# A change to a kernel

A Trainium2 kernel in raw Bass. Each change is traced through the code before it is run; then its result is given, and at the end why.

## The inputs

From the reference program:

~~~python
kernel_name = 'mk_seq_preln_d2_jaxref_r8_461a20'
~~~

The reference program's inputs, by name, type and shape:

~~~text
L0_attn_resid_pre: float32 [2, 1024, 256]
L0_attn_Wq: float32 [2048, 256]
L0_attn_Wk: float32 [2048, 256]
L0_attn_Wv: float32 [2048, 256]
L0_attn_Wo: float32 [256, 2048]
L0_ffn_w_gate_up: float32 [2048, 256]
L0_ffn_w_proj: float32 [256, 1024]
L1_attn_in_proj_weight: float32 [1024, 256]
L1_attn_conv1d_weight: float32 [512, 4]
L1_attn_x_proj_weight: float32 [160, 512]
L1_attn_dt_proj_weight: float32 [512, 128]
L1_attn_dt_proj_bias: float32 [512]
L1_attn_A_log: float32 [512, 16]
L1_attn_D: float32 [512]
L1_attn_out_proj_weight: float32 [256, 512]
L1_ffn_w_gate: float32 [256, 1024]
L1_ffn_w_up: float32 [256, 1024]
L1_ffn_w_down: float32 [1024, 256]
~~~

## The kernel

This version passes the check below. Parts that the changes do not touch are left out, as marked.

~~~python
import math
from contextlib import ExitStack
import numpy as np
import concourse.bass as bass
from concourse import mybir
F32 = mybir.dt.float32
F32R = mybir.dt.float32r
BF16 = mybir.dt.bfloat16
ACT = mybir.ActivationFunctionType
ALU = mybir.AluOpType
AX_X = mybir.AxisListType.X
P = 128
BANK = 512
B, S, D = 2, 1024, 256
KD = D // P
TILES = S // P
H, DH = 16, 128
PAIRS = H // 2
F = 4 * D
KF = F // P
GROUP = 64
DI, DN, DR, DC = 512, 16, 128, 4
DT = DI // P
CLIP = 1024.0
MASKED = -1.0e32
LN_EPS = 1e-5
# ... lines 27 to 33 stand in the diff
        def sem(name):
            return ctx.enter_context(nc.semaphore(name))
        def dram(name, shape, dt):
            return nc.dram_tensor(name, shape, dt).ap()
        def place(stack, name, shape, dt=F32):
            return stack.enter_context(nc.sbuf_tensor(name, shape, dt))
        x = place(ctx, "x", [P, B * TILES, D])
        ident = place(ctx, "ident", [P, P])
        ident_bf = place(ctx, "ident_bf", [P, P], BF16)
        half_neg = place(ctx, "half_neg", [P, TILES])
        stats = place(ctx, "stats", [P, TILES, 6])
        mv = place(ctx, "mv", [P, TILES, 2])
        rstd = place(ctx, "rstd", [P, TILES])
        negA = place(ctx, "negA", [P, DN * DT])
        vecs = place(ctx, "vecs", [P, DT * (DC + 2)])
        conv_w = vecs[:, 0:DT * DC]
        dt_bias = vecs[:, DT * DC:DT * (DC + 1)]
        skip_d = vecs[:, DT * (DC + 1):DT * (DC + 2)]
# ... lines 52 to 57 stand in the diff
        mem = ExitStack()
        q_raw = place(mem, "q_raw", [P, NQ])
        q_bf = place(mem, "q_bf", [P, NQ], BF16)
# ... lines 61 to 66 left out
        q_T = place(mem, "q_T", [P, NQ])
        alog = place(mem, "alog", [P, DN * DT])
        mem.close()
# ... lines 70 to 93 stand in the diff
        dn_hi = place(mem, "dn_hi", [P, KF, D], F32R)
        dn_lo = place(mem, "dn_lo", [P, KF, D], F32R)
        f_xn = place(mem, "f_xn", [P, 2, D])
        f_xh = place(mem, "f_xh", [P, 2, D], F32R)
        f_xl = place(mem, "f_xl", [P, 2, D], F32R)
        f_sg = place(mem, "f_sg", [P, 2, BANK])
# ... lines 100 to 118 left out
        mem = ExitStack()
# ... lines 120 to 159 left out
        post_mem.close()
        mem.close()
        m_xn = m_y[:, 0:2, :].rearrange("p a n -> p (a n)").rearrange("p (t d) -> p t d", d=D)
        ends = {e: sem(f"{e}_phases") for e in ("sp", "pe", "act", "dve", "pool")}
        seen = sem("seen")
        x_in_s, const_in = sem("x_in"), sem("const_in")
        q_in, q_step, q_mul, q_act, q_tp, q_ev, q_out = (sem(n) for n in (
            "q_in", "q_step", "q_mul", "q_act", "q_transposed", "q_evacuated", "q_stored"))
        pool_const = sem("pool_const")
# ... lines 169 to 179 stand in the diff
                "fw_in", "fw_hi", "fw_lo", "f_stat", "f_mv", "f_eps", "f_rstd", "f_xn", "f_xt_full", "f_xt_hi",
                "f_xt_lo", "f_gu_full", "f_silu", "f_h_done", "f_sumsq", "f_meansq", "f_inv", "f_abs",
                "f_step", "f_sparse", "f_ht_full", "f_ht_hi", "f_ht_lo", "f_dn_full", "f_res", "out_stored"))
        (mw_in, mw_hi, mw_lo, m_pad, m_in_full, m_in_read, m_tap, m_conv, m_silu, m_xc_hi, m_xc_lo, m_xd_full,
         m_xd_read, m_xd_lo, m_bc_out, m_dt_full, m_dt_act, m_sp, m_pre, bc_in0, bc_in1, da_done,
         db_done, scan_done, hc_done, y_added, hc_dve, yz_done, y_hi, y_lo, m_o_full, m_o_added) = (
            sem(n) for n in (
                "mw_in", "mw_hi", "mw_lo", "m_pad", "m_in_full", "m_in_read", "m_tap", "m_conv", "m_silu",
                "m_xc_hi", "m_xc_lo", "m_xd_full", "m_xd_read", "m_xd_lo", "m_bc_out", "m_dt_full", "m_dt_act",
# ... lines 189 to 194 stand in the diff
            for other in ends:
                if other != me:
                    eng.wait_ge(ends[other], number)
        def passes(exact_weights=False):
            return ((0, 0), (1, 0)) if exact_weights else ((0, 0), (0, 1), (1, 0))
        def s_bank(n):
            return 2 * (n % 2)
# ... lines 202 to 205 left out
        def _(sp):
            for b in range(B):
                sp.dma_start(x[:, b * TILES:(b + 1) * TILES, :],
                             x_in[b].rearrange("(t p) d -> p t d", p=P)).then_inc(x_in_s, 16)
            sp.dma_start(q_raw[:, 0:KD * 2 * F], wgu0_in).then_inc(q_in, 16)
            sp.dma_start(q_raw[:, KD * 2 * F:NQ], wp0_in).then_inc(q_in, 16)
            sp.dma_start(alog[:, :], alog_in).then_inc(const_in, 16)
            sp.dma_start(vecs[:, :], vec_in).then_inc(const_in, 16)
            sp.wait_ge(q_ev, 12)
            sp.dma_start(wgu0_q, q_T[:, 0:KD * 2 * F]).then_inc(q_out, 16)
            sp.dma_start(wp0_q, q_T[:, KD * 2 * F:NQ]).then_inc(q_out, 16)
            sp.wait_ge(q_out, 32)
            sp.wait_ge(x_in_s, 32)
            sp.wait_ge(const_in, 32)
            phase_end(sp, "sp", PH_QUANT)
            for b in range(B):
                first = PAIRS * b
# ... lines 223 to 238 stand in the diff
            sp.wait_ge(fw_in, 32)
            phase_end(sp, "sp", PH_F0)
            for b in range(B):
                sp.dma_start(m_wraw[:, :], win_in).then_inc(mw_in, 16)
                at = 0
                for n, (src, cols) in enumerate(((wx_in, DT * (DR + 2 * DN)), (wdt_in, DI), (wout_in, DT * D))):
# ... lines 245 to 247 left out
                    sp.dma_start(m_wraw[:, at:at + cols] if at + cols <= 2 * KD * DI else m_delta[:, 0, 0:cols],
# ... lines 249 to 272 left out
            with sp.Fori(0, B * TILES // 2) as it:
                sp.wait_ge(f_res, (it + B * TILES // 2) * 2 + 2 + 2)
                sp.sem_inc(seen, 1)
                sp.dma_start(out[bass.ds(it * 2 * P, 2 * P), :].rearrange("(t p) d -> p t d", p=P),
                             x[:, bass.ds(it * 2, 2), :]).then_inc(out_s, 16)
            sp.wait_ge(out_s, 16 * (B * TILES // 2))
        def pe_norm(pe, n, xn, LN=None):
            for half in range(2):
                for k in range(KD):
                    for t in range(4):
                        if k == 0:
                            pe.wait_ge(n_xn, TILES * n + 4 * half + t + 1)
# ... lines 285 to 316 stand in the diff
            n = (qt + 1) * P
            if n <= P:
                return 0, n, [(0, 2 * P)]
            if n <= BANK:
                return 0, n, [(0, n)]
# ... lines 322 to 348 stand in the diff
                idx = first + j
                r0 = max(0, j - 4 * g)
                pe.wait_ge(pt_read, p * 24 + (idx + 1))
                for r in range(r0, 4):
# ... lines 353 to 359 stand in the diff
                r0 = max(0, j - 4 * g)
                pe.wait_ge(pt_read, p * 24 + (idx + 1 + 2))
                if j == 0:
                    pe.wait_ge(z_read, p * 4 + (2 * u + g + 1))
                    pe.wait_ge(v_read, p * 2 + 2)
                mm = nc.tensor.matmul(ps[:, 6 + g, r0 * P:BANK], v_sb[:, j, u * DH:(u + 1) * DH],
# ... lines 366 to 397 stand in the diff
                    mm = nc.tensor.matmul(cols, z_sb[:, h, t * P:(t + 1) * P], wo_sb[:, h, :],
                                          start=(h == 0), stop=(h == H - 1))
                mm.then_inc(o_full, 1)
        def pe_ffn(pe, kind, n_bodies):
            first = kind * n_bodies
            exact = kind == 0
            def xt(p):
                for j in range(2):
                    pe.wait_ge(f_xn_s, p * 2 + (j + 1))
                    for k in range(KD):
                        mm = nc.tensor.transpose(ps[:, 4, j * D + k * P:j * D + (k + 1) * P],
                                                 f_xn[:, j, k * P:(k + 1) * P], ident[:, :])
                    mm.then_inc(f_xt, 1)
            def gate_up(p, j):
                pe.wait_ge(f_xt_lo, p + 1)
                for c in range(2):
                    s = 2 * j + c
                    pe.wait_ge(f_hd, p * 4 + (s + 1))
                    for half in range(2):
                        seq = [(a, w, k) for a, w in passes(exact) for k in range(KD)]
                        for i, (a, w, k) in enumerate(seq):
                            mm = nc.tensor.matmul(ps[:, 2 * (s % 2) + half, :],
# ... lines 420 to 423 left out
            def down(p, j):
                for q in range(2):
# ... lines 426 to 430 left out
                    for i in range(4):
                        blk = 4 * q + i
                        mm = nc.tensor.transpose(ps[:, 5 + q, i * P:(i + 1) * P],
# ... lines 434 to 437 left out
                seq = [(a, w, k) for a, w in passes(exact) for k in range(KF)]
                for i, (a, w, k) in enumerate(seq):
                    mm = nc.tensor.matmul(ps[:, 7, j * D:(j + 1) * D], (f_hh, f_hl)[a][:, j, k * P:(k + 1) * P],
# ... lines 441 to 456 left out
        def pe_mamba_pre(pe, b):
            for e in range(2 * DT):
                for c in range(2):
# ... lines 460 to 462 left out
                    seq = [(a, w, k) for a, w in passes() for k in range(KD)]
# ... lines 464 to 481 left out
            for e in range(DT):
# ... lines 483 to 485 left out
                for c in range(2):
                    if e == 0:
                        pe.wait_ge(m_xd_lo, 2 * b + c + 1)
                    for i, (a, w) in enumerate(passes()):
                        mm = nc.tensor.matmul(ps[:, (4 + 2 * e + c) % 8, :], (wdt_hi, wdt_lo)[w][:, e * P:(e + 1) * P],
# ... lines 491 to 493 left out
        def pe_mamba_post(pe, b):
            pe.wait_ge(y_lo, DT * (b + 1))
            for t in range(TILES):
                cols = ps[:, t, 0:D]
                seq = [(a, w, k) for a, w in passes() for k in range(DT)]
                for i, (a, w, k) in enumerate(seq):
                    mm = nc.tensor.matmul(cols, (m_yh, m_yl)[a][:, k, t * P:(t + 1) * P],
# ... lines 501 to 503 left out
        def _(pe):
            pe.wait_ge(q_step, 8)
            pe.wait_ge(pool_const, 4)
            for n in range(12):
                if n >= 8:
                    pe.wait_ge(q_ev, n - 7)
                bank = ps[:, n % 8, :].bitcast(BF16)
                for i in range(4):
# ... lines 512 to 517 left out
                    mm = nc.tensor.transpose(bank[:, i * P:(i + 1) * P], q_abs[:, off:off + P], ident_bf[:, :])
# ... lines 519 to 537 left out
            pe_ffn(pe, 1, B * TILES // 2)
        def act_norm(act, n, hi):
            for half in range(2):
                for k in range(KD):
                    act.wait_ge(n_tp, 4 * n + 2 * half + k + 1)
                    nc.scalar.activation(hi[:, k, half * BANK:(half + 1) * BANK], ps[:, 2 * half + k, :],
# ... lines 544 to 556 stand in the diff
                act.wait_ge(v_full, p * 2 + (m + 1))
                act.wait_ge(pv_done, p * 24 + 3)
                nc.scalar.activation(v_sb[:, 4 * m:4 * m + 4, :].rearrange("p t n -> p (t n)"),
# ... lines 560 to 616 stand in the diff
        def act_ffn(act, kind, n_bodies):
            first = kind * n_bodies
            def xt_hi(p):
                act.wait_ge(f_xt, p * 2 + 2)
                nc.scalar.activation(f_xh[:, :, :].rearrange("p j d -> p (j d)"), ps[:, 4, :],
                                     ACT.Copy).then_inc(f_xt_hi, 1)
            def silu(p, s):
                act.wait_ge(f_gu, p * 4 + (s + 1))
                nc.scalar.activation(f_sg[:, s % 2, :], ps[:, 2 * (s % 2), :], ACT.Silu).then_inc(f_silu, 1)
# ... lines 626 to 657 left out
        def mamba_weights():
            flat3 = "p k n -> p (k n)"
# ... lines 660 to 668 left out
        def act_mamba_pre(act, b):
            act.wait_ge(m_pad, b + 1)
            for e in range(2 * DT):
                for c in range(2):
                    act.wait_ge(m_in_full, 16 * b + 2 * e + c + 1)
                    bank = ps[:, (2 * e + c) % 8, :]
# ... lines 675 to 720 left out
        def _(act):
# ... lines 722 to 752 left out
        def dve_norm(dve, n, b, xn, lo, hi):
# ... lines 754 to 762 left out
            for half in range(2):
                for k in range(KD):
                    dve.wait_ge(n_hi, 4 * n + 2 * half + k + 1)
                    cols = slice(half * BANK, (half + 1) * BANK)
                    nc.vector.tensor_tensor(lo[:, k, cols], ps[:, 2 * half + k, :], hi[:, k, cols].bitcast(F32),
                                            ALU.subtract).then_inc(n_lo, 1)
        def dve_attention(dve, b):
            first = PAIRS * b
            def head_bias(p, u):
                if not isinstance(p, int) or p != first:
                    dve.wait_ge(masked, (p - 1) * 16 + (8 * u + 8))
                nc.vector.tensor_scalar(bias[:, u, :], ramp[:, :], slopes[:, bass.ds((p - first) * 2 + u, 1)],
                                        None, ALU.mult).then_inc(bias_ready, 1)
            def qk(p, m):
                dve.wait_ge(hi_done, p * 4 + (m + 1))
                src = ps[:, s_bank(m):s_bank(m) + 2, :].rearrange("p a n -> p (a n)")
                if m % 2 == 0:
                    nc.vector.scalar_tensor_tensor(qk_lo[:, m, :], src, SCALE, qk_hi[:, m, :].bitcast(F32),
                                                   ALU.mult, ALU.subtract).then_inc(s_read, 1)
# ... lines 782 to 829 stand in the diff
        def dve_residual(dve, b, full, added):
            for t in range(TILES):
                dve.wait_ge(full, TILES * b + t + 1)
                nc.vector.tensor_tensor(x[:, b * TILES + t, :], ps[:, t, 0:D],
                                        x[:, b * TILES + t, :], ALU.add).then_inc(added, 1)
        def dve_ffn(dve, kind, n_bodies):
            first = kind * n_bodies
            def norm(p):
                for j in range(2):
                    row = x[:, bass.ds((p - first) * 2 + j, 1), :].rearrange("p o d -> p (o d)")
                    nc.vector.bn_stats(stats[:, j, :], row).then_inc(f_stat, 1)
                for j in range(2):
                    dve.wait_ge(f_stat, p * 2 + (j + 1))
                    dve.sem_inc(seen, 1)
                    nc.vector.bn_aggr(mv[:, j, :], stats[:, j, :]).then_inc(f_mv, 1)
                for j in range(2):
                    row = x[:, bass.ds((p - first) * 2 + j, 1), :].rearrange("p o d -> p (o d)")
                    dve.wait_ge(f_rstd, p + 1)
                    nc.vector.tensor_scalar(f_xn[:, j, :], row, mv[:, j, 0:1], rstd[:, j:j + 1],
                                            ALU.subtract, ALU.mult).then_inc(f_xn_s, 1)
# ... lines 850 to 1009 left out
        def _(dve):
# ... lines 1011 to 1063 left out
            dve_ffn(dve, 1, B * TILES // 2)
        def pool_norm(pool, n):
            pool.wait_ge(n_mv, TILES * (n + 1))
            nc.gpsimd.tensor_scalar(rstd[:, :], mv[:, :, 1], LN_EPS, None, ALU.add).then_inc(n_eps, 1)
            pool.wait_ge(n_eps, n + 1)
# ... lines 1069 to 1098 stand in the diff
        def pool_ffn(pool, kind, n_bodies):
            first = kind * n_bodies
            def norm(p):
                pool.wait_ge(f_mv, p * 2 + 2)
                pool.sem_inc(seen, 1)
                nc.gpsimd.tensor_scalar(rstd[:, 0:2], mv[:, 0:2, 1], LN_EPS, None, ALU.add).then_inc(f_eps, 1)
                pool.wait_ge(f_eps, p + 1)
                nc.gpsimd.tensor_tensor(rstd[:, 0:2], rstd[:, 0:2], half_neg[:, 0:2], ALU.pow).then_inc(f_rstd, 1)
            def body(p, last):
                if kind == 0:
                    for j in range(2):
                        pool.wait_ge(f_ss, p * 2 + (j + 1))
                        pool.wait_ge(f_res, p * 2 + (j + 1))
                        pool.sem_inc(seen, 1)
                        nc.gpsimd.tensor_scalar(f_inv[:, j:j + 1], f_ssq[:, j:j + 1], 1.0 / F, RMS_EPS,
                                                ALU.mult, ALU.add).then_inc(f_ssp, 1)
# ... lines 1115 to 1123 left out
        def pool_mamba_scan(pool, b):
            with pool.Fori(0, DN // 2) as it:
                for v in range(2):
                    for e in range(DT - 1):
# ... lines 1128 to 1133 left out
                        nc.gpsimd.tensor_tensor(m_y[:, e, :], m_y[:, e, :], m_h[:, e, :],
                                                ALU.add).then_inc(y_added, 1)
        @block.gpsimd
        def _(pool):
            nc.gpsimd.memset(ident[:, :], 0.0).then_inc(pool_const, 1)
            nc.gpsimd.memset(ident_bf[:, :], 0.0).then_inc(pool_const, 1)
            pool.wait_ge(pool_const, 2)
            for m in (ident, ident_bf):
                nc.gpsimd.affine_select(out=m[:, :], in_=m[:, :], compare_op=ALU.not_equal, fill=1.0, base=0,
                                        pattern=[[-1, P]], channel_multiplier=1).then_inc(pool_const, 1)
            nc.gpsimd.memset(half_neg[:, :], -0.5).then_inc(pool_const, 1)
# ... lines 1145 to 1150 stand in the diff
                if b == 0:
                    nc.gpsimd.iota(ramp[:, :], [[1, S]], base=-(S - P), channel_multiplier=0,
                                   allow_small_or_imprecise_dtypes=True).then_inc(pool_const, 1)
                    pool.wait_ge(pool_const, 6)
                    nc.gpsimd.affine_select(out=ramp[:, :], in_=ramp[:, :], compare_op=ALU.is_ge, fill=MASKED,
                                            base=S - P, pattern=[[-1, S]], channel_multiplier=1)\
                        .then_inc(pool_const, 1)
                phase_end(pool, "pool", LN_A[b])
                pool_attention(pool, b)
                phase_end(pool, "pool", LN_A[b] + 1)
                phase_end(pool, "pool", LN_A[b] + 2)
            pool_ffn(pool, 0, B * TILES // 2)
            phase_end(pool, "pool", PH_F0)
# ... lines 1164 to 1170 left out
            pool_ffn(pool, 1, B * TILES // 2)
# ... lines 1172 to 1174 left out
def kernel(L0_attn_resid_pre, L0_attn_Wq, L0_attn_Wk, L0_attn_Wv, L0_attn_Wo, L0_ffn_w_gate_up, L0_ffn_w_proj,
# ... lines 1176 to 1180 left out
    def rows(w):
        w = np.asarray(w)
        return w.reshape(-1, P, w.shape[1]).transpose(1, 0, 2).reshape(P, -1)
# ... lines 1184 to 1195 stand in the diff
        "win_in": rows(np.asarray(L1_attn_in_proj_weight).T),
        "wx_in": rows(np.asarray(L1_attn_x_proj_weight).T),
        "wdt_in": rows(np.asarray(L1_attn_dt_proj_weight).T),
        "wout_in": rows(np.asarray(L1_attn_out_proj_weight).T),
        "vec_in": np.concatenate([channels(L1_attn_conv1d_weight), channels(L1_attn_dt_proj_bias),
                                  channels(L1_attn_D)], axis=1),
        "alog_in": np.asarray(L1_attn_A_log).reshape(DT, P, DN).transpose(1, 2, 0).reshape(P, DN * DT),
        "wgu1_in": rows(np.concatenate([np.asarray(L1_ffn_w_gate), np.asarray(L1_ffn_w_up)], axis=1)),
# ... lines 1204 to 1213 left out
~~~

## The check

Each version is built for the chip and then run in the instruction-level simulator with its race detector on. The run must end, and the outputs must be finite and agree with the reference within bounds. A version can fail by a data race, a semaphore race, a deadlock, NaN or inf, wrong values, a read of memory that it has not written, or a refusal by the build. The simulator fills memory that was never written with NaN and refuses most reads of bytes that still belong to an earlier tile.

## Change 1, to the kernel above

~~~diff
--- before.py
+++ after.py
@@ -27,7 +27,7 @@
 RMS_EPS = float(np.finfo(np.float32).eps)
 SCALE = 1.0 / math.sqrt(DH)
 BIG = 3.0e38
-def program(nc, x_in, slopes_in, wqkv_in, wo_in, wgu0_in, wp0_in, win_in, wx_in, wdt_in,
+def program(nc, x_in, slopes_in, wqk_in, wv_in, wo_in, wgu0_in, wp0_in, win_in, wx_in, wdt_in,
             wout_in, vec_in, alog_in, wgu1_in, wdn1_in, out):
     ctx = ExitStack()
     with ctx:
@@ -52,6 +52,7 @@
         ps = ctx.enter_context(nc.psum_tensor("ps", [P, 8, BANK], F32))
         wgu0_q = dram("wgu0_q", (P, KD * 2 * F), F32)
         wp0_q = dram("wp0_q", (P, KF * D), F32)
+        z_dram = dram("z_dram", (P, H * S), F32)
         bc_dram = dram("bc_dram", (B * 2 * DN, S), F32)
         NQ = KD * 2 * F + KF * D
         NG = NQ // GROUP
@@ -70,24 +71,32 @@
         mem = ExitStack()
         a_xh = place(mem, "a_xh", [P, KD, S], F32R)
         a_xl = place(mem, "a_xl", [P, KD, S], F32R)
-        w_raw = place(mem, "w_raw", [P, KD, 3, 2 * DH])
-        w_hi = place(mem, "w_hi", [P, KD, 3, 2 * DH], F32R)
-        w_lo = place(mem, "w_lo", [P, KD, 3, 2 * DH], F32R)
+        wqk_raw = place(mem, "wqk_raw", [P, KD, 2, 2 * DH])
+        wqk_hi = place(mem, "wqk_hi", [P, KD, 2, 2 * DH], F32R)
+        wqk_lo = place(mem, "wqk_lo", [P, KD, 2, 2 * DH], F32R)
+        wv_raw = place(mem, "wv_raw", [P, KD, 2 * DH])
+        wv_hi = place(mem, "wv_hi", [P, KD, 2 * DH], F32R)
+        wv_lo = place(mem, "wv_lo", [P, KD, 2 * DH], F32R)
         qk_hi = place(mem, "qk_hi", [P, 4, S], F32R)
         qk_lo = place(mem, "qk_lo", [P, 4, S], F32R)
         v_sb = place(mem, "v_sb", [P, TILES, 2 * DH])
         ramp = place(mem, "ramp", [P, S])
         bias = place(mem, "bias", [P, 2, S])
         slopes = place(mem, "slopes", [P, H])
-        prob = [place(mem, "prob0", [P, 4, S // 2]), place(mem, "prob1", [P, 4, S])]
+        prob = place(mem, "prob", [P, TILES * (TILES + 1) // 2 * P])
         pt = place(mem, "pt", [P, 3, BANK])
         nmax = place(mem, "nmax", [P, 16])
         rsum = place(mem, "rsum", [P, 16])
         rinv = place(mem, "rinv", [P, 16])
+        z_buf = place(mem, "z_buf", [P, 2, BANK])
+        mem.close()
+        a_xn = prob[:, 0:TILES * D].rearrange("p (t d) -> p t d", d=D)
+        mem = ExitStack()
         z_sb = place(mem, "z_sb", [P, H, S])
+        wo_sb = place(mem, "wo_sb", [P, H, D])
         mem.close()
-        a_xn = prob[1][:, :, :].rearrange("p a n -> p (a n)")[:, 0:TILES * D].rearrange("p (t d) -> p t d", d=D)
-        wo_sb = prob[1][:, :, :].rearrange("p a n -> p (a n)").rearrange("p (h d) -> p h d", d=D)
+        def causal_row(qt):
+            return qt * (qt + 1) // 2 * P, (qt + 1) * P
         mem = ExitStack()
         gu_hi = place(mem, "gu_hi", [P, KD, 2 * F], F32R)
         gu_lo = place(mem, "gu_lo", [P, KD, 2 * F], F32R)
@@ -169,11 +178,11 @@
         n_stat, n_mv, n_eps, n_rstd, n_xn, n_tp, n_hi, n_lo = (sem(n) for n in (
             "n_stat", "n_mv", "n_eps", "n_rstd", "n_xn", "n_transposed", "n_hi", "n_lo"))
         (w_in, w_hi_s, w_lo_s, s_full, s_read, hi_done, v_full, v_read, bias_ready, masked, exp_done,
-         recip_done, norm_done, pt_full, pt_read, pv_done, z_read, wo_in_s, o_full, o_added) = (
+         recip_done, norm_done, pt_full, pt_read, pv_done, z_read, z_st0, z_st1, wo_in_s, o_full, o_added) = (
             sem(n) for n in (
                 "w_in", "w_hi_ready", "w_lo_ready", "s_full", "s_read", "qk_hi_ready", "v_full", "v_read",
                 "bias_ready", "scores_masked", "exp_done", "recip_done", "norm_done", "pt_full", "pt_read",
-                "pv_done", "z_read", "wo_in", "o_full", "o_added"))
+                "pv_done", "z_read", "z_stored0", "z_stored1", "wo_in", "o_full", "o_added"))
         (fw_in, fw_hi, fw_lo, f_stat, f_mv, f_eps, f_rstd, f_xn_s, f_xt, f_xt_hi, f_xt_lo, f_gu, f_silu, f_hd,
          f_ss, f_ssp, f_inv_s, f_absd, f_step, f_sp, f_ht, f_ht_hi, f_ht_lo, f_dn, f_res, out_s) = (
             sem(n) for n in (
@@ -189,6 +198,7 @@
                 "m_softplus", "m_pre", "bc_in0", "bc_in1", "da_done", "db_done",
                 "scan_done", "hc_done", "y_added", "hc_dve", "yz_done", "y_hi", "y_lo", "m_o_full", "m_o_added"))
         bc_in = (bc_in0, bc_in1)
+        z_st = (z_st0, z_st1)
         block = ctx.enter_context(nc.Block())
         def phase_end(eng, me, number):
             eng.drain().then_inc(ends[me], 1)
@@ -223,16 +233,36 @@
                 phase_end(sp, "sp", LN_A[b])
                 if b == 0:
                     sp.dma_start(slopes[:, :], slopes_in).then_inc(const_in, 16)
-                sp.dma_start(w_raw[:, :, :, :], wqkv_in[0]).then_inc(w_in, 16)
-                with sp.Fori(1, PAIRS) as q:
-                    sp.wait_ge(w_lo_s, q + first)
-                    sp.sem_inc(seen, 1)
-                    sp.dma_start(w_raw[:, :, :, :].rearrange("p a b c -> p (a b c)"),
-                                 wqkv_in[bass.ds(q, 1)].rearrange("o p k m c -> (o p) (k m c)")).then_inc(w_in, 16)
-                sp.wait_ge(w_in, 16 * PAIRS * (b + 1))
+                def weights(q):
+                    sp.dma_start(wqk_raw[:, :, :, :].rearrange("p k m c -> p (k m c)"),
+                                 wqk_in[bass.ds(q, 1)].rearrange("o p n -> (o p) n")).then_inc(w_in, 16)
+                    sp.dma_start(wv_raw[:, :, :].rearrange("p k c -> p (k c)"),
+                                 wv_in[bass.ds(q, 1)].rearrange("o p n -> (o p) n")).then_inc(w_in, 16)
+                def pair(q, load):
+                    for u in range(2):
+                        for g in range(2):
+                            sp.wait_ge(z_read, (q + first) * 4 + (2 * u + g + 1 + 2))
+                            sp.sem_inc(seen, 1)
+                            sp.dma_start(z_dram[:, bass.ds((q * 2 + u) * S + g * BANK, BANK)],
+                                         z_buf[:, g, :]).then_inc(z_st[g], 16)
+                            if load and u == 0 and g == 0:
+                                sp.wait_ge(w_lo_s, (q + first) * 2 + 4)
+                                sp.sem_inc(seen, 1)
+                                weights(q + 2)
+                weights(0)
+                sp.wait_ge(w_lo_s, first * 2 + 2)
+                weights(1)
+                with sp.Fori(0, PAIRS - 2) as q:
+                    pair(q, True)
+                pair(PAIRS - 2, False)
+                pair(PAIRS - 1, False)
+                sp.wait_ge(w_in, 32 * PAIRS * (b + 1))
+                for g in range(2):
+                    sp.wait_ge(z_st[g], 16 + 16 * H * (b + 1))
                 phase_end(sp, "sp", LN_A[b] + 1)
-                sp.dma_start(wo_sb, wo_in).then_inc(wo_in_s, 16)
-                sp.wait_ge(wo_in_s, 16 * (b + 1))
+                sp.dma_start(z_sb[:, :, :].rearrange("p h s -> p (h s)"), z_dram).then_inc(wo_in_s, 16)
+                sp.dma_start(wo_sb[:, :, :], wo_in).then_inc(wo_in_s, 16)
+                sp.wait_ge(wo_in_s, 32 * (b + 1))
                 phase_end(sp, "sp", LN_A[b] + 2)
             sp.dma_start(gu_hi[:, :, :].bitcast(F32).rearrange("p k n -> p (k n)"), wgu0_q).then_inc(fw_in, 16)
             sp.dma_start(dn_hi[:, :, :].bitcast(F32).rearrange("p k n -> p (k n)"), wp0_q).then_inc(fw_in, 16)
@@ -285,32 +315,38 @@
                         mm = nc.tensor.transpose(ps[:, 2 * half + k, t * P:(t + 1) * P],
                                                  xn[:, 4 * half + t, k * P:(k + 1) * P], ident[:, :])
                     mm.then_inc(n_tp, 1)
-        def pe_qk(pe, p, static):
-            pe.wait_ge(w_lo_s, p + 1)
-            for m in range(4):
-                if not static:
-                    pe.wait_ge(s_read, p * 20 + (m - 1))
-                elif m >= 2:
-                    pe.wait_ge(s_read, p * 20 + (m - 1))
-                u, kind = m // 2, m % 2
-                for c in range(2):
-                    bank = ps[:, s_bank(m) + c, :]
-                    seq = [(a, w, k) for a, w in passes() for k in range(KD)]
-                    for i, (a, w, k) in enumerate(seq):
-                        mm = nc.tensor.matmul(bank, (w_hi, w_lo)[w][:, k, kind, u * DH:(u + 1) * DH],
-                                              (a_xh, a_xl)[a][:, k, c * BANK:(c + 1) * BANK],
-                                              start=(i == 0), stop=(i == len(seq) - 1))
-                mm.then_inc(s_full, 1)
+        def base(p):
+            return p * 20 + 8
+        def use_of(k, last=False):
+            if last:
+                return k - 4
+            return k - 4 + 2 * (k >= 8)
+        QK_USE = (4, 5, 14, 15)
+        NEXT_SCORES = 16
+        def pe_qk(pe, p, m, count):
+            pe.wait_ge(w_lo_s, p * 2 + 1)
+            if count is not None:
+                pe.wait_ge(s_read, count)
+            u, kind = m // 2, m % 2
+            for c in range(2):
+                bank = ps[:, s_bank(m) + c, :]
+                seq = [(a, w, k) for a, w in passes() for k in range(KD)]
+                for i, (a, w, k) in enumerate(seq):
+                    mm = nc.tensor.matmul(bank, (wqk_hi, wqk_lo)[w][:, k, kind, u * DH:(u + 1) * DH],
+                                          (a_xh, a_xl)[a][:, k, c * BANK:(c + 1) * BANK],
+                                          start=(i == 0), stop=(i == len(seq) - 1))
+            mm.then_inc(s_full, 1)
         def pe_v(pe, p):
+            pe.wait_ge(w_lo_s, p * 2 + 2)
             for m in range(2):
-                pe.wait_ge(s_read, p * 20 + (4 + 2 + m + 1))
+                pe.wait_ge(s_read, base(p) + (m - 1))
                 for t in range(4):
                     tok = (4 * m + t) * P
                     cols = ps[:, s_bank(m) + t // 2, (t % 2) * 2 * DH:(t % 2 + 1) * 2 * DH]
                     seq = [(a, w, k) for a, w in passes() for k in range(KD)]
                     for i, (a, w, k) in enumerate(seq):
                         mm = nc.tensor.matmul(cols, (a_xh, a_xl)[a][:, k, tok:tok + P],
-                                              (w_hi, w_lo)[w][:, k, 2, :],
+                                              (wv_hi, wv_lo)[w][:, k, :],
                                               start=(i == 0), stop=(i == len(seq) - 1))
                 mm.then_inc(v_full, 1)
         def score_cols(qt):
@@ -322,27 +358,25 @@
             if n < BANK + 2 * P:
                 return 2 * P, n, [(0, 2 * P), (2 * P, n)]
             return 0, n, [(0, BANK), (BANK, n)]
-        def pe_scores(pe, p, u, g, after_qk):
-            for i in range(4):
-                k = 8 * u + 4 * g + i
-                qt = 4 * g + i
-                if after_qk and i < 2:
-                    pe.wait_ge(s_read, p * 20 + (3 + i))
-                elif k in (4, 5):
-                    pe.wait_ge(v_read, p * 2 + (k - 3))
-                else:
-                    pe.wait_ge(s_read, p * 20 + (4 + k - 1))
-                o, n, cuts = score_cols(qt)
-                flat = ps[:, s_bank(k):s_bank(k) + 2, :].rearrange("p a n -> p (a n)")
-                for lo_c, hi_c in cuts:
-                    for j, (a, w) in enumerate(passes()):
-                        mm = nc.tensor.matmul(flat[:, o + lo_c:o + hi_c],
-                                              (qk_hi, qk_lo)[a][:, 2 * u, qt * P:(qt + 1) * P],
-                                              (qk_hi, qk_lo)[w][:, 2 * u + 1, lo_c:hi_c],
-                                              start=(j == 0), stop=(j == 2))
-                mm.then_inc(s_full, 1)
+        def pe_scores(pe, p, k, count):
+            u, qt = k // 8, k % 8
+            if count is None:
+                pe.wait_ge(v_read, p * 2 + (k - 3))
+            else:
+                pe.wait_ge(s_read, count)
+            o, n, cuts = score_cols(qt)
+            flat = ps[:, s_bank(k):s_bank(k) + 2, :].rearrange("p a n -> p (a n)")
+            for lo_c, hi_c in cuts:
+                for j, (a, w) in enumerate(passes()):
+                    mm = nc.tensor.matmul(flat[:, o + lo_c:o + hi_c],
+                                          (qk_hi, qk_lo)[a][:, 2 * u, qt * P:(qt + 1) * P],
+                                          (qk_hi, qk_lo)[w][:, 2 * u + 1, lo_c:hi_c],
+                                          start=(j == 0), stop=(j == 2))
+            mm.then_inc(s_full, 1)
         PT_FIRST = {(0, 0): 0, (0, 1): 4, (1, 0): 12, (1, 1): 16}
-        def pe_values(pe, p, u, g):
+        def pe_values(pe, p, u, g, between):
+            def row(r):
+                return causal_row(4 * g + r)[0]
             blocks = 4 * (g + 1)
             first = PT_FIRST[u, g]
             def transposes(j):
@@ -353,7 +387,7 @@
                     if j == 0:
                         pe.wait_ge(norm_done, p * 16 + (8 * u + 4 * g + r + 1))
                     mm = nc.tensor.transpose(ps[:, 4 + idx % 2, r * P:(r + 1) * P],
-                                             prob[g][:, r, j * P:(j + 1) * P], ident[:, :])
+                                             prob[:, row(r) + j * P:row(r) + (j + 1) * P], ident[:, :])
                 mm.then_inc(pt_full, 1)
             def product(j):
                 idx = first + j
@@ -366,32 +400,42 @@
                                       pt[:, idx % 3, r0 * P:BANK], start=(j == 0), stop=(j == blocks - 1))
                 mm.then_inc(pv_done, 1)
                 return mm
-            transposes(0)
-            for j in range(1, blocks):
-                transposes(j)
-                product(j - 1)
-            product(blocks - 1)
+            for j in range(blocks + 1):
+                for work in between.get(j, ()):
+                    work()
+                if j < blocks:
+                    transposes(j)
+                if j:
+                    product(j - 1)
         def pe_attention(pe, b):
             first = PAIRS * b
             def body(p, last):
+                B0 = base(p)
+                def score(k):
+                    use = use_of(k, last)
+                    return lambda: pe_scores(pe, p, k, None if k < 6 else B0 + (use - 1))
+                def next_score(k):
+                    return lambda: pe_scores(pe, p + 1, k, B0 + (NEXT_SCORES + k - 1))
                 pe_v(pe, p)
-                pe_scores(pe, p, 0, 1, False)
-                pe_values(pe, p, 0, 0)
-                pe_scores(pe, p, 1, 0, False)
-                pe_values(pe, p, 0, 1)
-                pe_scores(pe, p, 1, 1, False)
-                pe_values(pe, p, 1, 0)
+                pe_values(pe, p, 0, 0, {0: [score(4), score(5)], 1: [score(6)], 2: [score(7)]})
                 if not last:
-                    pe_qk(pe, p + 1, False)
-                    pe_scores(pe, p + 1, 0, 0, True)
-                pe_values(pe, p, 1, 1)
-            pe_qk(pe, first, True)
-            pe_scores(pe, first, 0, 0, True)
+                    for m in (0, 1):
+                        pe_qk(pe, p + 1, m, B0 + (QK_USE[m] - 1))
+                pe_values(pe, p, 0, 1, {1: [score(8)], 2: [score(9)], 3: [score(10)], 4: [score(11)]})
+                pe_values(pe, p, 1, 0, {0: [score(12), score(13)], 1: [score(14)], 2: [score(15)]})
+                if not last:
+                    for m in (2, 3):
+                        pe_qk(pe, p + 1, m, B0 + (QK_USE[m] - 1))
+                pe_values(pe, p, 1, 1, {} if last else {i + 1: [next_score(i)] for i in range(4)})
+            for m in range(4):
+                pe_qk(pe, first, m, None if m < 2 else 20 * first + m - 1)
+            for k in range(4):
+                pe_scores(pe, first, k, 20 * first + 4 + k - 1)
             with pe.Fori(0, PAIRS - 1) as it:
                 body(it + first, False)
             body(first + PAIRS - 1, True)
         def pe_out(pe, b):
-            pe.wait_ge(wo_in_s, 16 * (b + 1))
+            pe.wait_ge(wo_in_s, 32 * (b + 1))
             for t in range(TILES):
                 cols = ps[:, t, 0:D]
                 for h in range(H):
@@ -544,13 +588,16 @@
                                          ACT.Copy).then_inc(n_hi, 1)
         def act_attention(act, b):
             first = PAIRS * b
-            def split(p):
-                act.wait_ge(w_in, p * 16 + 16)
-                nc.scalar.activation(w_hi[:, :, :, :].rearrange("p a b c -> p (a b c)"),
-                                     w_raw[:, :, :, :].rearrange("p a b c -> p (a b c)"),
+            flat4, flat3 = "p a b c -> p (a b c)", "p a b -> p (a b)"
+            def split_qk(p):
+                act.wait_ge(w_in, p * 32 + 32)
+                nc.scalar.activation(wqk_hi[:, :, :, :].rearrange(flat4), wqk_raw[:, :, :, :].rearrange(flat4),
                                      ACT.Copy).then_inc(w_hi_s, 1)
-            def qk(p, m):
-                act.wait_ge(s_full, p * 20 + (m + 1))
+            def split_v(p):
+                nc.scalar.activation(wv_hi[:, :, :].rearrange(flat3), wv_raw[:, :, :].rearrange(flat3),
+                                     ACT.Copy).then_inc(w_hi_s, 1)
+            def qk(p, m, use):
+                act.wait_ge(s_full, use + 1)
                 nc.scalar.activation(qk_hi[:, m, :], ps[:, s_bank(m):s_bank(m) + 2, :].rearrange("p a n -> p (a n)"),
                                      ACT.Copy, scale=SCALE if m % 2 == 0 else 1.0).then_inc(hi_done, 1)
             def v(p, m):
@@ -560,57 +607,53 @@
                                      ps[:, s_bank(m):s_bank(m) + 2, :].rearrange("p a n -> p (a n)"),
                                      ACT.Copy).then_inc(v_read, 1)
             def exps(p, k):
-                g, i = (k // 4) % 2, k % 4
-                n = (4 * g + i + 1) * P
+                at, n = causal_row(k % 8)
                 act.wait_ge(masked, p * 16 + (k + 1))
-                nc.scalar.activation(prob[g][:, i, 0:n], prob[g][:, i, 0:n], ACT.Exp, bias=nmax[:, k:k + 1],
+                nc.scalar.activation(prob[:, at:at + n], prob[:, at:at + n], ACT.Exp, bias=nmax[:, k:k + 1],
                                      scale=-1.0, accum_out=rsum[:, k:k + 1]).then_inc(exp_done, 1)
-            def pts(p, idx):
+            def pts(p, u, g, j):
+                idx = PT_FIRST[u, g] + j
                 act.wait_ge(pt_full, p * 24 + (idx + 1))
                 act.wait_ge(pv_done, p * 24 + (idx + 1))
-                g = 0 if idx < 4 or 12 <= idx < 16 else 1
-                j = idx - {0: 0, 1: 4, 3: 12, 4: 16, 5: 16, 2: 4}[idx // 4]
                 r0 = max(0, j - 4 * g)
                 nc.scalar.activation(pt[:, idx % 3, r0 * P:BANK], ps[:, 4 + idx % 2, r0 * P:BANK],
                                      ACT.Copy).then_inc(pt_read, 1)
             def z(p, u, g):
-                act.wait_ge(pv_done, p * 24 + (PV_LAST[u, g] + 3))
-                nc.scalar.activation(z_sb[:, bass.ds((p - first) * 2 + u, 1), g * BANK:(g + 1) * BANK]
-                                     .rearrange("p o n -> p (o n)"), ps[:, 6 + g, :],
-                                     ACT.Copy).then_inc(z_read, 1)
-            PV_LAST = {(0, 0): 4, (0, 1): 12, (1, 0): 16, (1, 1): 24}
+                act.wait_ge(pv_done, p * 24 + (PT_FIRST[u, g] + 4 * (g + 1) + 3))
+                act.wait_ge(z_st[g], p * 32 + (16 * u + 16))
+                nc.scalar.activation(z_buf[:, g, :], ps[:, 6 + g, :], ACT.Copy).then_inc(z_read, 1)
             def body(p, last):
+                B0 = base(p)
+                if not last:
+                    split_qk(p + 1)
                 v(p, 0)
                 v(p, 1)
-                for i in range(4):
-                    pts(p, i)
-                    exps(p, 4 + i)
-                z(p, 0, 0)
-                if not last:
-                    split(p + 1)
-                for i in range(4):
-                    exps(p, 8 + i)
-                    pts(p, 4 + 2 * i)
-                    pts(p, 5 + 2 * i)
-                z(p, 0, 1)
-                for i in range(4):
-                    exps(p, 12 + i)
-                    pts(p, 12 + i)
-                z(p, 1, 0)
-                if not last:
-                    for m in range(4):
-                        qk(p + 1, m)
-                for i in range(4):
+                for u in range(2):
+                    pts(p, u, 0, 0)
+                    exps(p, 8 * u + 4)
+                    pts(p, u, 0, 1)
+                    exps(p, 8 * u + 5)
+                    pts(p, u, 0, 2)
+                    pts(p, u, 0, 3)
+                    z(p, u, 0)
+                    exps(p, 8 * u + 6)
+                    exps(p, 8 * u + 7)
                     if not last:
-                        exps(p + 1, i)
-                    pts(p, 16 + 2 * i)
-                    pts(p, 17 + 2 * i)
-                z(p, 1, 1)
-            split(first)
+                        if u == 0:
+                            split_v(p + 1)
+                        for m in (2 * u, 2 * u + 1):
+                            qk(p + 1, m, B0 + QK_USE[m])
+                    for j in range(8):
+                        pts(p, u, 1, j)
+                        if 1 <= j <= 4 and not (last and u == 1):
+                            exps(p if u == 0 else p + 1, 8 + j - 1 if u == 0 else j - 1)
+                    z(p, u, 1)
+            split_qk(first)
+            split_v(first)
             for m in range(4):
-                qk(first, m)
-            for i in range(4):
-                exps(first, i)
+                qk(first, m, 20 * first + m)
+            for k in range(4):
+                exps(first, k)
             with act.Fori(0, PAIRS - 1) as it:
                 body(it + first, False)
             body(first + PAIRS - 1, True)
@@ -782,48 +825,49 @@
                 else:
                     nc.vector.tensor_tensor(qk_lo[:, m, :], src, qk_hi[:, m, :].bitcast(F32),
                                             ALU.subtract).then_inc(s_read, 1)
-            def scores(p, k):
-                u, g, i = k // 8, (k // 4) % 2, k % 4
-                o, n, _ = score_cols(4 * g + i)
-                tile = prob[g][:, i, 0:n]
-                dve.wait_ge(s_full, p * 20 + (4 + k + 1))
+            def scores(p, k, use):
+                at, n = causal_row(k % 8)
+                o = score_cols(k % 8)[0]
+                tile = prob[:, at:at + n]
+                dve.wait_ge(s_full, use + 1)
                 flat = ps[:, s_bank(k):s_bank(k) + 2, :].rearrange("p a n -> p (a n)")
                 nc.vector.tensor_scalar(tile, flat[:, o:o + n], CLIP, -CLIP, ALU.min, ALU.max).then_inc(s_read, 1)
-                dve.wait_ge(bias_ready, p * 2 + (u + 1))
-                dve.wait_ge(s_read, p * 20 + (4 + k + 1))
+                dve.wait_ge(bias_ready, p * 2 + (k // 8 + 1))
+                dve.wait_ge(s_read, use + 1)
                 dve.sem_inc(seen, 1)
-                nc.vector.tensor_tensor_reduce(out=tile, in0=tile, in1=bias[:, u, S - n:S], scale=-1.0, scalar=BIG,
-                                               op0=ALU.add, op1=ALU.min,
+                nc.vector.tensor_tensor_reduce(out=tile, in0=tile, in1=bias[:, k // 8, S - n:S], scale=-1.0,
+                                               scalar=BIG, op0=ALU.add, op1=ALU.min,
                                                accum_out=nmax[:, k:k + 1]).then_inc(masked, 1)
             def recip(p, k):
                 dve.wait_ge(exp_done, p * 16 + (k + 1))
                 nc.vector.reciprocal(rinv[:, k:k + 1], rsum[:, k:k + 1]).then_inc(recip_done, 1)
+            def four(p, k0, use0):
+                for i in range(4):
+                    scores(p, k0 + i, use0 + i)
+                    if i:
+                        recip(p, k0 + i - 1)
+                recip(p, k0 + 3)
             def body(p, last):
-                for k in range(4, 16):
-                    scores(p, k)
-                    recip(p, k - 2)
-                    if k == 9 and not last:
-                        head_bias(p + 1, 0)
-                recip(p, 14)
-                recip(p, 15)
+                B0 = base(p)
+                four(p, 4, B0)
+                if not last:
+                    head_bias(p + 1, 0)
+                    qk(p + 1, 0)
+                    qk(p + 1, 1)
+                four(p, 8, B0 + use_of(8, last))
+                four(p, 12, B0 + use_of(12, last))
                 if not last:
                     head_bias(p + 1, 1)
-                    for m in range(4):
-                        qk(p + 1, m)
-                    for k in range(4):
-                        scores(p + 1, k)
-                        if k >= 2:
-                            recip(p + 1, k - 2)
+                    qk(p + 1, 2)
+                    qk(p + 1, 3)
+                    four(p + 1, 0, B0 + NEXT_SCORES)
             dve.wait_ge(const_in, 48)
             dve.wait_ge(pool_const, 7)
             head_bias(first, 0)
             head_bias(first, 1)
             for m in range(4):
                 qk(first, m)
-            for k in range(4):
-                scores(first, k)
-                if k >= 2:
-                    recip(first, k - 2)
+            four(first, 0, 20 * first + 4)
             with dve.Fori(0, PAIRS - 1) as it:
                 body(it + first, False)
             body(first + PAIRS - 1, True)
@@ -1069,30 +1113,38 @@
             nc.gpsimd.tensor_tensor(rstd[:, :], rstd[:, :], half_neg[:, :], ALU.pow).then_inc(n_rstd, 1)
         def pool_attention(pool, b):
             first = PAIRS * b
-            def split(p):
-                pool.wait_ge(w_hi_s, p + 1)
+            def split_qk(p):
                 flat = "p a b c -> p (a b c)"
-                nc.gpsimd.tensor_tensor(w_lo[:, :, :, :].rearrange(flat), w_raw[:, :, :, :].rearrange(flat),
-                                        w_hi[:, :, :, :].bitcast(F32).rearrange(flat),
+                pool.wait_ge(w_hi_s, p * 2 + 1)
+                nc.gpsimd.tensor_tensor(wqk_lo[:, :, :, :].rearrange(flat), wqk_raw[:, :, :, :].rearrange(flat),
+                                        wqk_hi[:, :, :, :].bitcast(F32).rearrange(flat),
+                                        ALU.subtract).then_inc(w_lo_s, 1)
+            def split_v(p):
+                flat = "p a b -> p (a b)"
+                pool.wait_ge(w_hi_s, p * 2 + 2)
+                nc.gpsimd.tensor_tensor(wv_lo[:, :, :].rearrange(flat), wv_raw[:, :, :].rearrange(flat),
+                                        wv_hi[:, :, :].bitcast(F32).rearrange(flat),
                                         ALU.subtract).then_inc(w_lo_s, 1)
             def norm(p, k):
-                g, i = (k // 4) % 2, k % 4
-                n = (4 * g + i + 1) * P
+                at, n = causal_row(k % 8)
                 pool.wait_ge(recip_done, p * 16 + (k + 1))
                 pool.sem_inc(seen, 1)
-                nc.gpsimd.tensor_scalar(prob[g][:, i, 0:n], prob[g][:, i, 0:n], rinv[:, k:k + 1], 1.0,
+                nc.gpsimd.tensor_scalar(prob[:, at:at + n], prob[:, at:at + n], rinv[:, k:k + 1], 1.0,
                                         ALU.mult, ALU.mult).then_inc(norm_done, 1)
             def body(p, last):
-                for k in range(2, 16):
+                if not last:
+                    split_qk(p + 1)
+                for k in range(4, 16):
                     norm(p, k)
-                    if k == 8 and not last:
-                        split(p + 1)
+                    if k == 7 and not last:
+                        split_v(p + 1)
                 if not last:
-                    norm(p + 1, 0)
-                    norm(p + 1, 1)
-            split(first)
-            norm(first, 0)
-            norm(first, 1)
+                    for k in range(4):
+                        norm(p + 1, k)
+            split_qk(first)
+            split_v(first)
+            for k in range(4):
+                norm(first, k)
             with pool.Fori(0, PAIRS - 1) as it:
                 body(it + first, False)
             body(first + PAIRS - 1, True)
@@ -1145,6 +1197,8 @@
             pool.sem_inc(pv_done, 3)
             pool.sem_inc(y_added, 6)
             pool.sem_inc(hc_dve, 4)
+            pool.sem_inc(z_st0, 16)
+            pool.sem_inc(z_st1, 16)
             phase_end(pool, "pool", PH_QUANT)
             for b in range(B):
                 pool_norm(pool, b)
@@ -1184,12 +1238,14 @@
     def channels(v):
         v = np.asarray(v).reshape(DT, P, -1)
         return v.transpose(1, 0, 2).reshape(P, -1)
-    qkv = np.stack([np.asarray(w) for w in (L0_attn_Wq, L0_attn_Wk, L0_attn_Wv)])
-    qkv = qkv.reshape(3, PAIRS, 2 * DH, KD, P).transpose(1, 4, 3, 0, 2)
+    def pairs(*ws):
+        w = np.stack([np.asarray(w) for w in ws]).reshape(len(ws), PAIRS, 2 * DH, KD, P)
+        return w.transpose(1, 4, 3, 0, 2).reshape(PAIRS, P, -1)
     arrays = {
         "x_in": np.asarray(L0_attn_resid_pre),
         "slopes_in": np.broadcast_to(np.array(_alibi_slopes(H), np.float32), (P, H)),
-        "wqkv_in": qkv,
+        "wqk_in": pairs(L0_attn_Wq, L0_attn_Wk),
+        "wv_in": pairs(L0_attn_Wv),
         "wo_in": rows(np.asarray(L0_attn_Wo).T).reshape(P, H, D),
         "wgu0_in": rows(L0_ffn_w_gate_up),
         "wp0_in": rows(L0_ffn_w_proj),
~~~

### Trace

1. The diff, in order.
   - Signature: `wqkv_in` is split into `wqk_in` and `wv_in`.
   - DRAM: new `z_dram` (P, H*S).
   - SBUF: `w_*` becomes `wqk_*` and `wv_*`; `prob` becomes one triangle; `z_buf` is added; `z_sb` and `wo_sb` move to a fresh `mem` after `mem.close()`; `a_xn` aliases `prob`.
   - Semaphores: `z_st0` and `z_st1`.
   - SP: weights loaded two DMAs per pair, z stores, then a `z_sb`/`wo_sb` load.
   - PE, ACT, DVE: a new order of uses of banks 0-3, counted by `s_full` and `s_read`.
   - Pool: splits and norms reordered; 16 added to each `z_st`.
   - Host: `pairs` builds the weight arrays.

2. Use counts. The prologue makes 4 qk and 4 score uses, so `base(p)` = 20p+8. A middle body runs k=4..7 (uses 0-3), qk 0,1 (4,5), k=8..15 (6-13), qk 2,3 (14,15) and next k=0..3 (16-19), which is 20. The last body makes 12 uses. The total is 8+7*20+12 = 160 = 20*8, so batch 1 starts at `20*first` correctly.

3. Bank reuse.
   - `pe_v` m=0 waits for B0-1, which is the read of k=2 in banks 0,1. m=1 waits for B0, which is k=3.
   - k=4 and k=5 wait on `v_read`. k=6 waits for B0+1, the read of k=4.
   - qk 0 waits for B0+3 (k=6 read). k=8 waits for B0+5 (qk 0's low part read). qk 2 waits for B0+13 (k=14 read). Next k=0 waits for B0+15 (qk 2 read).
   - In the last body `use_of(8, True)` = 4, wait B0+3, the read of k=6. All match two-slot alternation.

4. Can `qk_hi` be overwritten early? ACT `qk(p + 1, 0, B0 + 4)` waits for `s_full` B0+5, after k=7, the last score with m=0,1. For m=2 it waits for B0+15, after k=15. Matmuls complete in program order according to the Trainium skill's TensorE page, so earlier readers are done.

5. Can a `prob` row be overwritten while it is transposed? DVE k=8 writes row 0 after `s_full` of k=8, and PE issues that inside values(0,1), behind every transpose of values(0,0). k=12 follows values(0,1). Next k=0..3 follow values(1,0). Next k=4 follows values(1,1). Rows are disjoint: row 7 ends at 3584+1024 = 4608 = 36*128.

6. Weights. `weights(1)` waits for `w_lo_s` first*2+2. In pair q, `weights(q + 2)` waits for 2(q+first)+4, when both splits of pair q+1 are done. ACT waits for the whole 32p+32, and no later load is in flight before that count has been seen. ACT `split_qk(p + 1)` follows its own `qk(p, 3)` wait, so PE has finished `wqk_hi` of p. `split_v(p + 1)` follows the `v_full` wait.

7. z path. Each `z_st[g]` starts at 16 and gains 32 per pair. `z` waits for 32p+16u+16, which says all earlier stores of that slot landed. At p=8 that is 272 = 16+16*16. SP's closing count 16+16*16*(b+1) agrees. SP's +2 on `z_read` fits the PE line `p * 4 + (2 * u + g + 1)` with an initial 2; the setup line for that is left out. The Trainium skill's DMA page wants a DMA semaphore at 0 on first DMA use, whereas these begin at 16. The Pool increment is ordered by the PH_QUANT phase and the counts are consistent; whether a checker objects is not visible.

8. Deadlock? In values(0,1), PE's k=8 needs DVE's low part of qk 0, which needs ACT's `qk(p + 1, 0)`, issued before `pts(0, 1, 0)`. k=10 needs DVE to read k=8, which needs no later PE work. ACT `exps(8)` comes after `pts` j=1, and DVE `recip(8)` after scores 9, which PE issues at j=2. values(1,0) follows the same form. ACT's `split_qk(p + 1)` needs a load issued in pair p-1 (or the prologue). SP's `w_lo_s` wait depends on `split_v`, which is behind exps 7 and norm 7 and needs no further z store. No cycle appears.

9. Space and overlays, as byte offsets from the start of the attention `mem`:
   - `a_xh`, `a_xl` to 16384; `wqk_*` to 28672; `wv_*` to 34816; `qk_hi` to 51200; `qk_lo` to 67584; `v_sb` to 75776.
   - `ramp` 75776-79872; `bias` to 88064; `slopes` to 88128; the total is 116992, well within the partition.
   - The new `mem`: `z_sb` 0-65536, `wo_sb` 65536-81920.

   The question is whether anything under these must survive into batch 1. `slopes`, loaded for b == 0 only, lies above 81920. `ramp` lies wholly under `wo_sb`, at floats 2560-3583 of it, which are heads 10 to 13.

10. Is `ramp` rebuilt? The only printed writers are `iota` and `affine_select`, under `if b == 0:`, before batch 0's LN_A phase. After batch 0's attention, SP runs `sp.dma_start(wo_sb[:, :, :], wo_in)`, which replaces `ramp`. In batch 1, `head_bias` reads `ramp[:, :]` times `slopes` for every head. Before the change, `z_sb` had its own space and `wo_sb` aliased `prob[1]`, so `ramp` survived.

11. The effect. The bytes were written, the accesses are separated by phases and the values are finite weights, so neither NaN nor a race follows. Batch 1 loses the ALiBi slope and the `MASKED` entries of the diagonal block. Token 0 then attends to 128 tokens instead of one. Clipped scores, a true row maximum and a positive sum keep the softmax finite.

12. The remaining places. `z_dram` is loaded only after every store has been waited for, and batch 1 stores come after `wo_in_s`. `head_bias` for the next pair waits for masked 16p+8 and 16p+16, which its own engine has already issued. The `pairs` layout (pair, P, k, m, c) matches the tiles.

13. Weighing. The certain fault is `wo_sb` over `ramp` between the batches, on every schedule; it should appear as wrong finite outputs for batch 1. The pre-charged DMA semaphore is only a minor doubt. The forecast is wrong values.

Verdict before the run: it gives wrong values (chance of passing: 4 in 100).

### Result

The version read memory that it had not written, or went out of bounds.

~~~text
RuntimeError: Attempt to read data for sbuf tensor ramp (id: 36) accessed memory that's potentially conflicting with
  - wo_sb (line 39, 
~~~

## Trying a fix

Steps 9 and 10 found it. The message, cut after "line 39,", names `ramp` as read and `wo_sb` as conflicting: bytes 75776-79872 inside 65536-81920. Filled for batch 0 only, `ramp` must lie clear of `wo_sb`; exchanging it with `bias`, rewritten in batch 1 before reading, supplies that without more space.

~~~diff
--- before.py
+++ after.py
@@ -81,6 +81,6 @@
         qk_lo = place(mem, "qk_lo", [P, 4, S], F32R)
         v_sb = place(mem, "v_sb", [P, TILES, 2 * DH])
+        bias = place(mem, "bias", [P, 2, S])
         ramp = place(mem, "ramp", [P, S])
-        bias = place(mem, "bias", [P, 2, S])
         slopes = place(mem, "slopes", [P, H])
         prob = place(mem, "prob", [P, TILES * (TILES + 1) // 2 * P])
~~~

`bias` now takes 75776-83968 and `ramp` 83968-88064, above the end of `wo_sb` at 81920; `slopes` stays at 88064 and the total at 116992. Batch 1 calls `head_bias` for both heads before any score reads `bias`. No count changes. The remaining risk is a second fault in batch 1 or later that the early stop hid, such as the checker's view of the `z_st` semaphores that begin at 16. A pass is likely. Chance of passing: 88 in 100.

The patched version passed the check.

The pass confirms that `ramp` clear of `wo_sb` ends the refused read and that no further fault appears in this check; the patched version was not run on a chip. The patch cures the fault and gives up nothing of the change. It rests on placement alone: `ramp` starts 2048 bytes above the end of `wo_sb`, and `slopes`, also filled for batch 0 only, lies higher still, so no other place needs mending.

## Why change 1 failed

The deciding rule is the stated check: most reads of bytes that still belong to an earlier tile are refused, this one among them. The run therefore stops at that read, before any output is compared.

In the starting kernel `wo_sb` aliased `prob[1]` and `z_sb` had its own place in the same `mem`, so neither covered `ramp`.

A chip would be harmed by the code's own arithmetic: batch 1 would build its bias from output weights, losing slope and mask (not run).

The trace in hindsight. Steps 9 and 10 found the cause, with offsets that recount correctly. The forecast of wrong values missed the kind of failure at step 11: "The bytes were written, the accesses are separated by phases and the values are finite weights, so neither NaN nor a race follows." That sentence holds, but the step went straight on to the arithmetic of the softmax and took it that the batch 1 read would be allowed. It never tested the read against the check's own sentence, that the simulator "refuses most reads of bytes that still belong to an earlier tile". Step 13 inherited the slip.

Step 7's doubt about `z_st0` and `z_st1` starting at 16 before their first DMA applies equally to the patched version, which keeps both increments. This check raised no objection to them; its pass does not settle the point for a chip.

To carry over. When a change overlays tensors in SBUF, list each buffer that the next batch reads without refilling it first, here those filled only under `if b == 0:`, and check whether another tile is written over its bytes before that read. If it does, this simulator refuses most such reads by ownership before wrong values can be compared.
